# A change to a kernel

A Trainium2 kernel in raw Bass. Each change is traced through the code before it is run; then its result is given, and at the end why.

## The inputs

The reference program's inputs, by name, type and shape:

~~~text
x: float32 [1, 128, 512]
ctx_2048: float32 [1, 12544, 512]
L0_xattn_ln_w: float32 [512]
L0_xattn_ln_b: float32 [512]
L0_xattn_wq: float32 [2048, 512]
L0_xattn_wq_scale: float32 []
L0_xattn_q_in_scale: float32 [512]
L0_xattn_wqx: float32 [2048, 512]
L0_xattn_wqx_scale: float32 []
L0_xattn_qx_in_scale: float32 [512]
L0_xattn_wk: float32 [1024, 512]
L0_xattn_wk_scale: float32 []
L0_xattn_k_in_scale: float32 [512]
L0_xattn_wv: float32 [1024, 512]
L0_xattn_wv_scale: float32 []
L0_xattn_v_in_scale: float32 [512]
L0_xattn_w_kv_x: float32 [2048, 512]
L0_xattn_qln_w: float32 [128]
L0_xattn_qln_b: float32 [128]
L0_xattn_kln_w: float32 [128]
L0_xattn_kln_b: float32 [128]
L0_xattn_qxln_w: float32 [128]
L0_xattn_qxln_b: float32 [128]
L0_xattn_kxln_w: float32 [128]
L0_xattn_kxln_b: float32 [128]
L0_xattn_wproj: float32 [512, 4096]
L0_xattn_proj_w_scale: float32 []
L0_xattn_proj_in_scale: float32 []
L0_xattn_proj_smooth: float32 [4096]
L0_attn_ln_g: float32 [512]
L0_attn_ln_b: float32 [512]
L0_attn_Wq: float32 [512, 512]
L0_attn_bq: float32 [512]
L0_attn_Wk: float32 [512, 512]
L0_attn_bk: float32 [512]
L0_attn_Wv: float32 [512, 512]
L0_attn_bv: float32 [512]
L0_attn_Wo: float32 [512, 512]
L0_attn_bo: float32 [512]
L0_ffn_wg: float32 [32, 512]
L0_ffn_w1: float32 [32, 512, 192]
L0_ffn_v1: float32 [32, 512, 192]
L0_ffn_w2: float32 [32, 192, 512]
~~~

## The kernel

This version passes the check below. Parts that the changes do not touch are left out, as marked.

~~~python
from contextlib import ExitStack
import concourse.bass as bass
from concourse import mybir
ALU = mybir.AluOpType
ACT = mybir.ActivationFunctionType
AX = mybir.AxisListType.X
F32 = mybir.dt.float32
F16 = mybir.dt.float16
BF16 = mybir.dt.bfloat16
I32 = mybir.dt.int32
P = 128
T = 128
C = 512
NC = C // P
D = 128
NH = 16
G = 8
HPG = NH // G
S_CTX = 12544
TILES = 7
BLK = TILES * P
NBLK = S_CTX // BLK
HALF = BLK // 2
EPS = 1e-5
FP8_MAX = 448.0
W_UP = 256.0
V_UP = 16.0
Q_UP = 16.0
P_UP = 4096.0
UNITS = [(0, 1), (2, 3), (4, 5), (6,)]
TURNS = [(0, 4), (4, 7)]
SH = 16
SD = C // SH
E = 32
K_TOP = 8
F = 192
SLOTS = 8
BIG = 1e30
COLS = {}
# ... lines 40 to 46 left out
N_COLS = _at
SCALARS = ("wq", "wqx", "wk", "wv", "proj_w", "proj_in")
ROWS = 2 * C + len(SCALARS)
def build(nc, x, ctxT, wqT, wqxT, wkT, wvT, wkvT, wprojT, cols_in, rows_in, Wq, Wk, Wv, Wo, wgT, w1v1, w2, out):
    with ExitStack() as ctx:
        named = {}
        def sem(name):
            if name not in named:
                named[name] = ctx.enter_context(nc.semaphore(name))
            return named[name]
# ... lines 57 to 59 left out
        class Place:
            def __init__(self, at):
                self.at = at
            def put(self, name, shape, dt):
                n = size[dt]
                for k in shape[1:]:
                    n *= k
                t = nc.alloc_sbuf_tensor_at(name, shape, dt, offset=self.at)
                self.at += (n + 31) // 32 * 32
                assert self.at <= limit, (name, self.at, limit)
                return t
        small = Place((base0 + 31) // 32 * 32)
        ident = small.put("ident", [P, P], F32)
        causal = small.put("causal", [P, P], F32)
        cols = small.put("cols", [P, N_COLS], F32)
        rcp_in = small.put("rcp_in", [P, 4 * NC + 2 * NH], F32)
# ... lines 76 to 81 left out
        mx = small.put("mx", [P, NH], F32)
        nmx = small.put("nmx", [P, NH], F32)
        den = small.put("den", [P, NH], F32)
        rden = small.put("rden", [P, NH], F32)
        pscale = small.put("pscale", [P, 1], F32)
# ... lines 87 to 96 left out
        lsum = small.put("lsum", [P, NH], F32)
        xs = small.put("xs", [P, C], F32)
        slot_x = Place(small.at)
        def expert_slot(place, k):
            return (place.put(f"w1v1_{k}", [P, NC, 2 * F], F32), place.put(f"w2a_{k}", [P, C], F32),
                    place.put(f"w2b_{k}", [P, C], F32))
# ... lines 103 to 116 left out
        wproj_s = Place(b0).put("wproj_s", [P, 2 * NH, C], F32)
# ... lines 118 to 121 left out
        pm = Place(m0)
        coreq = pm.put("coreq", [P, NH, T], F32)
# ... lines 124 to 126 left out
        m1 = pm.at
        ctx_hl = pm.put("ctx_hl", [P, 2, NC, BLK], F16)
        kn = pm.put("kn", [P, 2, BLK], F32)
        khT = pm.put("khT", [P, 2, 2, BLK], F16)
        vhl = pm.put("vhl", [P, 4, 2, BLK], F16)
        kfull = pm.put("kfull", [P, BLK], F32)
        pr = pm.put("pr", [P, 2, BLK], F32)
        prT = pm.put("prT", [P, 2, 2, BLK], F16)
        acc = pm.put("acc", [P, NH, D], F32)
        pa = Place(m1)
        wqx_s = pa.put("wqx_s", [P, NC, NH * D], F32)
        y_bf = pa.put("y_bf", [P, 4 * NC, T], BF16)
        y_f = pa.put("y_f", [P, 4 * NC, T], F32)
        y_c = pa.put("y_c", [P, 4 * NC, T], F32)
        q_sb = pa.put("q_sb", [P, NH, D], F32)
        qT = pa.put("qT", [P, NH, T], F32)
        xq = y_c
        lnT = pa.put("lnT", [P, NC, T], F32)
        xn = pa.put("xn", [P, C], F32)
        pd = Place(m0 + NH * T * 4)
        sw = [pd.put(f"sw{k}", [P, NC, C], F32) for k in range(4)]
        assert pd.at <= m0 + NH * T * 4 + 32768
        pd = Place(m1)
        xoutq = pd.put("xoutq", [P, NH, T], F32)
        z_f = pd.put("z_f", [P, NH, T], F32)
        z_c = pd.put("z_c", [P, NH, T], F32)
        z_bf = pd.put("z_bf", [P, NH, T], BF16)
        assert pd.at <= m1 + (2 * NC * BLK * 2 + 2 * BLK * 4 + 4 * BLK * 2 + 8 * BLK * 2)
        slots_a = [expert_slot(Place(m0 + NH * T * 4 + 32768), 0)]
        pd = Place(m1 + (2 * NC * BLK * 2 + 2 * BLK * 4 + 4 * BLK * 2 + 8 * BLK * 2))
        a_xn = pd.put("a_xn", [P, C], F32)
        a_xT = pd.put("a_xT", [P, NC, T], F32)
        a_QT = pd.put("a_QT", [P, NC, T], F32)
        a_KT = pd.put("a_KT", [P, NC, T], F32)
        a_V = pd.put("a_V", [P, C], F32)
        a_o = pd.put("a_o", [P, C], F32)
        a_oT = pd.put("a_oT", [P, NC, T], F32)
        wg_s = pd.put("wg_s", [P, NC, E], F32)
        gate = pd.put("gate", [P, E], F32)
# ... lines 166 to 171 left out
        pd = Place(m1)
        a_P = pd.put("a_P", [P, 4, NC, T], F32)
# ... lines 174 to 176 left out
        SLOT_AFTER = ["context", "context", "proj", "proj", "proj", "proj", "proj", "proj"]
        ps = ctx.enter_context(nc.psum_tensor("ps", [P, 8, 512], F32))
        KV, TT, SS, OO = 0, 2, 5, 7
        def col(name, k=0):
            return cols[:, COLS[name][0] + k:COLS[name][0] + k + 1]
        def scalar(name):
            k = 2 * C + SCALARS.index(name)
            return rows[:, k:k + 1]
        def count(b, g, per_step, k):
            return b * (G * per_step) + (g * per_step + k)
        def on(b, g, k):
            return (b, g + k) if g + k < G else (b + 1, g + k - G)
        block = ctx.enter_context(nc.Block())
        @block.sync
        def _(sp):
            sp.dma_start(xs[:, :], x).then_inc(sem("x_in"), 16)
            sp.dma_start(cols[:, :], cols_in).then_inc(sem("cols_in"), 16)
            sp.dma_start(rows[:, :], rows_in.partition_broadcast(P)).then_inc(sem("rows_in"), 16)
# ... lines 195 to 198 left out
            ctx_view = ctxT.rearrange("(c p) t -> p c t", p=P)
            sp.dma_start(ctx_s[:, :, :], ctx_view[:, :, 0:BLK]).then_inc(sem("ctx_in"), 16)
            sp.wait_ge(sem("kproj_mm"), 2)
            sp.wait_ge(sem("vproj_mm"), 2)
            sp.dma_start(wkv_s[:, :, :], wkvT.rearrange("(c p) n -> p c n", p=P)).then_inc(sem("wkv_in"), 16)
            sp.wait_ge(sem("own_pv_mm"), 4)
            sp.wait_ge(sem("wkv_lo"), NC)
            sp.dma_start(wproj_s[:, :, :], wprojT.rearrange("(c p) n -> p c n", p=P)).then_inc(sem("wproj_in"), 16)
            with sp.Fori(0, NBLK - 1) as b:
                sp.wait_ge(sem("ctx_split"), b * TILES + TILES)
                sp.dma_start(ctx_s[:, :, :], ctx_view[:, :, bass.ds(b * BLK + BLK, BLK)]).then_inc(sem("ctx_in"), 16)
            def load_expert(slot, e):
                w13, wa, wb = slots[slot]
                s = sem(f"expert_in{slot}")
                sp.dma_start(w13[:, :, :], w1v1[e].rearrange("(c p) f -> p c f", p=P)).then_inc(s, 16)
                sp.dma_start(wa[:, :], w2[e][0:P, :]).then_inc(s, 16)
                sp.dma_start(wb[0:F - P, :], w2[e][P:F, :]).then_inc(s, 16)
            sp.wait_ge(sem("kv_mm"), NBLK * G * len(UNITS))
            for k, w in enumerate((Wq, Wk, Wv, Wo)):
                sp.dma_start(sw[k][:, :, :], w.rearrange("(c p) n -> p c n", p=P)).then_inc(sem(f"sw{k}_in"), 16)
            load_expert(0, 0)
            sp.wait_ge(sem("o_done"), NBLK * NH + 1)
            sp.dma_start(wg_s[:, :, :], wgT.rearrange("(c p) n -> p c n", p=P)).then_inc(sem("wg_in"), 16)
            sp.wait_ge(sem("proj_mm"), 1)
            for slot in range(1, SLOTS):
                load_expert(slot, slot)
# ... lines 225 to 237 left out
        def _(pe):
            def transposes(dst_bank, src, n, signal, group=4):
                for k in range(n):
                    mm = pe.transpose(ps[:, dst_bank + k // group, (k % group) * P:(k % group + 1) * P], src(k), ident[:, :])
                    if k % group == group - 1 or k == n - 1:
                        mm.then_inc(sem(signal), 1)
            def project(bank, xT, w, n_blocks, signal):
                for n in range(n_blocks):
                    for c in range(NC):
                        mm = pe.matmul(ps[:, bank + n, :], xT[:, c, :], w[:, c, n * 512:(n + 1) * 512],
                                       start=(c == 0), stop=(c == NC - 1))
                    mm.then_inc(sem(signal), 1)
            pe.wait_ge(sem("ident"), 1)
# ... lines 251 to 286 left out
            pe.wait_ge(sem("core"), 1)
            transposes(0, lambda k: q_sb[:, k, :], NH, "coreT_mm")
            def kv_unit(b, g, u, in_block=None):
                if g == 0:
                    pe.wait_ge(sem("ctx_split"), b * TILES + (UNITS[u][-1] + 1))
                first = isinstance(b, int) and b == 0 and g == 0 and u < 2
                if not first:
                    pe.wait_ge(sem("k_norm"), count(b, g, 4, u - 1))
                for i, t in enumerate(UNITS[u]):
                    o = ps[:, KV + u % 2, i * 2 * D:(i + 1) * 2 * D]
                    for c in range(NC):
                        for xp, wp in ((0, 0), (0, 1), (1, 0)):
                            mm = pe.matmul(o, ctx_hl[:, xp, c, t * P:(t + 1) * P], w_hl[:, wp, c, g, :],
                                           start=(c == 0 and xp + wp == 0), stop=(c == NC - 1 and xp == 1))
                mm.then_inc(sem("kv_mm"), 1)
            def k_turn(b, g, ring_full=True):
                pe.wait_ge(sem("k_norm"), count(b, g, 4, 4))
                for j, (t0, t1) in enumerate(TURNS):
                    if j == 1 and ring_full:
                        pe.wait_ge(sem("p_lo"), count(b, g - 2, 4, 3))
                    for t in range(t0, t1):
                        mm = pe.transpose(ps[:, TT + 1 + j, (t - t0) * P:(t - t0 + 1) * P], kn[:, g % 2, t * P:(t + 1) * P], ident[:, :])
                    mm.then_inc(sem("k_turn_mm"), 1)
            def scores(b, g, h):
                head = g * HPG + h
                if h == 0:
                    pe.wait_ge(sem("k_lo"), count(b, g, 2, 2))
                else:
                    pe.wait_ge(sem("probs"), count(b, g, 2, 1))
                for qp, kp in ((0, 0), (0, 1), (1, 0)):
                    for half in range(2):
                        mm = pe.matmul(ps[:, SS + half, 0:HALF], qx_hl[:, qp, head, :],
                                       khT[:, g % 2, kp, half * HALF:(half + 1) * HALF],
                                       start=(qp + kp == 0), stop=(qp == 1), skip_group_check=True)
                mm.then_inc(sem("scores_mm"), 1)
            def p_turn(b, g, h, keys_turned):
                pe.wait_ge(sem("probs"), count(b, g, 2, h + 1))
                for j, (t0, t1) in enumerate(TURNS):
                    bank = TT + (2 * h + j) % 3
                    if keys_turned and h != j:
                        pe.wait_ge(sem("k_full"), count(b, g + 1, 2, h + 1))
                    if (h, j) == (1, 1):
                        pe.wait_ge(sem("p_lo"), count(b, g, 4, 1))
                    for t in range(t0, t1):
                        mm = pe.transpose(ps[:, bank, (t - t0) * P:(t - t0 + 1) * P], pr[:, h, t * P:(t + 1) * P], ident[:, :])
                    mm.then_inc(sem("p_turn_mm"), 1)
            def outputs(b, g, h):
                pe.wait_ge(sem("p_lo"), count(b, g, 4, 2 * h + 2))
                if h == 0:
                    pe.wait_ge(sem("v_lo"), count(b, g, 4, 4))
                pe.wait_ge(sem("o_done"), count(b, g, 2, h + 1))
                for t in range(TILES):
                    for pp, vp in ((0, 0), (0, 1), (1, 0)):
                        mm = pe.matmul(ps[:, OO, 0:D], prT[:, h, pp, t * P:(t + 1) * P], vhl[:, g % 4, vp, t * P:(t + 1) * P],
                                       start=(t == 0 and pp + vp == 0), stop=(t == TILES - 1 and pp == 1))
                mm.then_inc(sem("pv_mm"), 1)
            def step(b, g, last):
                ahead = G - g if last else NBLK * G
                scores(b, g, 1)
                p_turn(b, g, 0, ahead > 1)
                if ahead > 2:
                    kv_unit(*on(b, g, 2), 1)
                    kv_unit(*on(b, g, 2), 2)
                p_turn(b, g, 1, ahead > 1)
                outputs(b, g, 0)
                if ahead > 2:
                    kv_unit(*on(b, g, 2), 3)
                if ahead > 1:
                    scores(*on(b, g, 1), 0)
                if ahead > 3:
                    kv_unit(*on(b, g, 3), 0)
                if ahead > 2:
                    k_turn(b, g + 2)
                outputs(b, g, 1)
            pe.wait_ge(sem("wkv_hi"), NC)
            pe.wait_ge(sem("wkv_lo"), NC)
            pe.wait_ge(sem("coreT"), 2 * NH)
            for g in range(2):
                for u in range(len(UNITS)):
                    kv_unit(0, g, u)
            k_turn(0, 0, ring_full=False)
            pe.wait_ge(sem("qx_hl"), 2)
            scores(0, 0, 0)
            kv_unit(0, 2, 0)
            pe.wait_ge(sem("k_full"), 2)
            k_turn(0, 1, ring_full=False)
            with pe.Fori(0, NBLK - 1) as b:
                for g in range(G):
                    step(b, g, False)
            for g in range(G):
                step(NBLK - 1, g, True)
            pe.wait_ge(sem("xout"), 1)
            transposes(0, lambda k: acc[:, k, :], NH, "xoutT_mm")
            pe.wait_ge(sem("wproj_in"), 16)
            for c in range(NH):
                pe.matmul(ps[:, 4, :], coreq[:, c, :], wproj_s[:, c, :], start=(c == 0), stop=False)
            pe.wait_ge(sem("xoutq"), 1)
            for c in range(NH):
                mm = pe.matmul(ps[:, 4, :], xoutq[:, c, :], wproj_s[:, NH + c, :], start=False, stop=(c == NH - 1))
            mm.then_inc(sem("proj_mm"), 1)
            pe.wait_ge(sem("a_xn"), 1)
            transposes(0, lambda k: a_xn[:, k * P:(k + 1) * P], NC, "a_xT_mm")
            pe.wait_ge(sem("a_xT"), NC)
            for k, (w, signal) in enumerate(((0, "a_QT_mm"), (1, "a_KT_mm"))):
                pe.wait_ge(sem(f"sw{w}_in"), 16)
                for m in range(NC):
                    for c in range(NC):
                        mm = pe.matmul(ps[:, 1 + k, m * T:(m + 1) * T], sw[w][:, c, m * P:(m + 1) * P], a_xT[:, c, :],
                                       start=(c == 0), stop=(c == NC - 1))
                mm.then_inc(sem(signal), 1)
            pe.wait_ge(sem("sw2_in"), 16)
            project(3, a_xT, sw[2], 1, "a_V_mm")
            pe.wait_ge(sem("a_QT"), NC)
            pe.wait_ge(sem("a_KT"), NC)
            for j in range(4):
                for m in range(NC):
                    mm = pe.matmul(ps[:, 4 + j, m * T:(m + 1) * T], a_QT[j * SD:(j + 1) * SD, m, :],
                                   a_KT[j * SD:(j + 1) * SD, m, :], start=True, stop=True)
                mm.then_inc(sem("a_scores_mm"), 1)
            pe.wait_ge(sem("a_probs"), SH)
            pe.wait_ge(sem("a_V"), 1)
            transposes(0, lambda k: a_P[:, k // 4, k % 4, :], SH, "a_PT_mm")
            pe.wait_ge(sem("a_PT"), 4)
            for k in range(SH):
                head = (k % 4) * 4 + k // 4
                mm = pe.matmul(ps[:, 4, head * SD:(head + 1) * SD], a_PT[:, k, :], a_V[:, head * SD:(head + 1) * SD],
                               start=True, stop=True)
            mm.then_inc(sem("a_pv_mm"), 1)
            pe.wait_ge(sem("a_o"), 1)
            transposes(0, lambda k: a_o[:, k * P:(k + 1) * P], NC, "a_oT_mm")
            pe.wait_ge(sem("a_oT"), 1)
            pe.wait_ge(sem("sw3_in"), 16)
            project(5, a_oT, sw[3], 1, "a_out_mm")
            pe.wait_ge(sem("e_xn"), 1)
            transposes(0, lambda k: a_xn[:, k * P:(k + 1) * P], NC, "e_xT_mm")
            pe.wait_ge(sem("e_xT"), 1)
            pe.wait_ge(sem("wg_in"), 16)
            for c in range(NC):
                mm = pe.matmul(ps[:, 1, 0:E], a_xT[:, c, :], wg_s[:, c, :], start=(c == 0), stop=(c == NC - 1))
            mm.then_inc(sem("logits_mm"), 1)
            pe.wait_ge(sem("gate"), 1)
            with pe.Fori(0, E // SLOTS) as it:
                def up(k):
                    pe.wait_ge(sem(f"expert_in{k}"), it * 48 + 48)
                    if k >= 2:
                        pe.wait_ge(sem("hid"), it * SLOTS + (k - 1))
                    for c in range(NC):
                        mm = pe.matmul(ps[:, 2 + k % 2, 0:2 * F], a_xT[:, c, :], slots[k][0][:, c, :],
                                       start=(c == 0), stop=(c == NC - 1))
                    mm.then_inc(sem("up_mm"), 1)
                def turn(k):
                    pe.wait_ge(sem("hid"), it * SLOTS + (k + 1))
                    if k >= 2:
                        pe.wait_ge(sem("hidT"), it * (2 * SLOTS) + (2 * k - 2))
                    pe.transpose(ps[:, 4 + k % 2, 0:T], hid[:, k % 2, 0:P], ident[:, :])
                    pe.transpose(ps[0:F - P, 4 + k % 2, T:2 * T], hid[:, k % 2, P:F], ident[:, :]).then_inc(sem("hid_turn_mm"), 1)
                def down(k):
                    pe.wait_ge(sem("hidT"), it * (2 * SLOTS) + (2 * k + 2))
                    pe.matmul(ps[:, 6, :], hidT[:, k % 2, 0, :], slots[k][1][:, :], start=(k == 0), stop=False)
                    pe.matmul(ps[:, 6, :], hidT[0:F - P, k % 2, 1, :], slots[k][2][0:F - P, :], start=False,
                              stop=(k == SLOTS - 1)).then_inc(sem("y_mm"), 1)
# ... lines 448 to 457 left out
        def _(act):
# ... lines 459 to 495 left out
            def v_high(b, g, u):
                act.wait_ge(sem("kv_mm"), count(b, g, 4, u + 1))
                n, t0 = len(UNITS[u]), UNITS[u][0]
                act.activation(vhl[:, g % 4, 0, t0 * P:(t0 + n) * P].rearrange("p (t d) -> p t d", d=D),
                               ps[:, KV + u % 2, 0:n * 2 * D].rearrange("p (t k d) -> p t k d", k=2, d=D)[:, :, 1, :], ACT.Copy,
                               scale=V_UP / W_UP).then_inc(sem("v_hi"), 1)
            def ctx_high(b, t):
                if t == 0:
                    act.wait_ge(sem("ctx_in"), b * 16 + 16)
                sl = slice(t * P, (t + 1) * P)
                act.activation(ctx_hl[:, 0, :, sl], ctx_s[:, :, sl], ACT.Copy).then_inc(sem("ctx_high"), 1)
            def k_affine(b, g, first=False):
                for j, (t0, t1) in enumerate(TURNS):
                    src = ps[:, TT + 1 + j, 0:(t1 - t0) * P]
                    act.wait_ge(sem("k_turn_mm"), count(b, g, 2, j + 1))
                    act.activation(khT[:, g % 2, 0, t0 * P:t1 * P], src, ACT.Identity, bias=col("kxln_b"),
                                   scale=col("kxln_w")).then_inc(sem("k_hi"), 1)
                    if not first:
                        act.wait_ge(sem("k_lo"), count(b, g, 2, j - 1))
                    act.activation(kfull[:, t0 * P:t1 * P], src, ACT.Identity, bias=col("kxln_b"),
                                   scale=col("kxln_w")).then_inc(sem("k_full"), 1)
            def exps(b, g, h):
                head = g * HPG + h
                act.wait_ge(sem("nm_new"), count(b, g, 2, h + 1))
                act.activation(pr[:, h, :].rearrange("p (a n) -> p a n", a=2), ps[:, SS:SS + 2, 0:HALF], ACT.Exp,
                               bias=nm_new[:, head:head + 1], scale=1.0 / Q_UP,
                               accum_out=rsum[:, head:head + 1]).then_inc(sem("probs"), 1)
                act.activation(alpha[:, head:head + 1], nm_old[:, head:head + 1], ACT.Exp, bias=nm_new[:, head:head + 1],
                               scale=-1.0).then_inc(sem("alpha"), 1)
            def p_high(b, g, h):
                for j, (t0, t1) in enumerate(TURNS):
                    act.wait_ge(sem("p_turn_mm"), count(b, g, 4, 2 * h + j + 1))
                    act.activation(prT[:, h, 0, t0 * P:t1 * P], ps[:, TT + (2 * h + j) % 3, 0:(t1 - t0) * P], ACT.Copy,
                                   scale=P_UP).then_inc(sem("p_hi"), 1)
            def step(b, g, last):
                ahead = G - g if last else NBLK * G
                split_on = g == G - 3 and not last
                def split(u):
                    if split_on:
                        act.wait_ge(sem("kv_mm"), count(b, G - 1, 4, u + 1))
                        for t in UNITS[u]:
                            ctx_high(b + 1, t)
                split(0)
                p_high(b, g, 0)
                exps(b, g, 1)
                if ahead > 2:
                    v_high(*on(b, g, 2), 1)
                    split(1)
                    v_high(*on(b, g, 2), 2)
                p_high(b, g, 1)
                split(2)
                if ahead > 2:
                    v_high(*on(b, g, 2), 3)
                split(3)
                if ahead > 1:
                    exps(*on(b, g, 1), 0)
                if ahead > 3:
                    v_high(*on(b, g, 3), 0)
                if ahead > 2:
                    k_affine(*on(b, g, 2))
# ... lines 556 to 560 left out
            k_affine(0, 0, first=True)
            exps(0, 0, 0)
            v_high(0, 2, 0)
            k_affine(0, 1)
            with act.Fori(0, NBLK - 1) as b:
                for g in range(G):
                    step(b, g, False)
            for g in range(G):
                step(NBLK - 1, g, True)
            act.wait_ge(sem("a_nmax"), 1)
            for k in range(SH):
                act.activation(a_P[:, k // 4, k % 4, :], a_P[:, k // 4, k % 4, :], ACT.Exp, bias=nmx[:, k:k + 1],
                               accum_out=den[:, k:k + 1]).then_inc(sem("a_probs"), 1)
            for n in range(4):
                act.wait_ge(sem("a_PT_mm"), n + 1)
                act.activation(a_PT[:, 4 * n:4 * n + 4, :], ps[:, n, :].rearrange("p (a d) -> p a d", d=T), ACT.Copy)\
                   .then_inc(sem("a_PT"), 1)
            act.wait_ge(sem("e_nmax"), 1)
            act.activation(gate[:, :], ps[:, 1, 0:E], ACT.Exp, bias=nmx[:, 0:1], accum_out=den[:, 0:1]).then_inc(sem("e_exp"), 1)
            with act.Fori(0, E // SLOTS) as it:
                for k in range(SLOTS):
# ... lines 582 to 586 left out
        def _(pool):
            links = [0]
            def link(ins):
                links[0] += 1
                ins.then_inc(sem("pool_link"), 1)
                pool.wait_ge(sem("pool_link"), links[0])
            link(pool.memset(ident[:, :], 0.0))
            pool.affine_select(out=ident[:, :], in_=ident[:, :], compare_op=ALU.not_equal, fill=1.0, base=0,
                               pattern=[[-1, P]], channel_multiplier=1).then_inc(sem("ident"), 1)
            link(pool.memset(causal[:, :], 0.0))
            pool.affine_select(out=causal[:, :], in_=causal[:, :], compare_op=ALU.is_ge, fill=-BIG, base=0,
                               pattern=[[-1, P]], channel_multiplier=1).then_inc(sem("causal"), 1)
            link(pool.memset(neghalf[:, :], -0.5))
            link(pool.memset(k_eps[:, :], EPS * W_UP * W_UP))
            def rstds(tag, n):
                pool.wait_ge(sem(f"var_{tag}"), 1)
                link(pool.tensor_scalar(vare[:, 0:n], mv[:, 0:n, 1], EPS, 1.0, ALU.add, ALU.mult))
                pool.tensor_tensor(rstd[:, 0:n], vare[:, 0:n], neghalf[:, 0:n], ALU.pow).then_inc(sem(f"rstd_{tag}"), 1)
# ... lines 605 to 609 left out
            def split_tile(b, t):
                sl = slice(t * P, (t + 1) * P)
                pool.wait_ge(sem("ctx_high"), b * TILES + (t + 1))
                pool.tensor_tensor(ctx_hl[:, 1, :, sl], ctx_s[:, :, sl], ctx_hl[:, 0, :, sl], ALU.subtract)\
                    .then_inc(sem("ctx_split"), 1)
            def k_rstd(b, g, u):
                n = len(UNITS[u])
                pool.wait_ge(sem("k_var"), count(b, g, 4, u + 1))
                pool.tensor_tensor(kvar[:, u % 2, 0:n], kmv[:, u % 2, 0:n, 1], k_eps[:, 0:n], ALU.add)\
                    .then_inc(sem("k_vare"), 1)
                pool.wait_ge(sem("k_vare"), count(b, g, 4, u + 1))
                pool.tensor_tensor(krstd[:, u % 2, 0:n], kvar[:, u % 2, 0:n], neghalf[:, 0:n], ALU.pow).then_inc(sem("k_rstd"), 1)
            def k_low(b, g):
                for j, (t0, t1) in enumerate(TURNS):
                    sl = slice(t0 * P, t1 * P)
                    pool.wait_ge(sem("k_full"), count(b, g, 2, j + 1))
                    pool.tensor_tensor(khT[:, g % 2, 1, sl], kfull[:, sl], khT[:, g % 2, 0, sl], ALU.subtract)\
                        .then_inc(sem("k_lo"), 1)
            def step(b, g, last):
                ahead = G - g if last else NBLK * G
                def split(u):
                    if g == G - 3 and not last:
                        for t in UNITS[u]:
                            split_tile(b + 1, t)
                split(0)
                if ahead > 2:
                    for u in range(1, len(UNITS)):
                        k_rstd(*on(b, g, 2), u)
                        split(u)
                if ahead > 3:
                    k_rstd(*on(b, g, 3), 0)
                if ahead > 2:
                    k_low(*on(b, g, 2))
# ... lines 643 to 658 left out
        def _(dve):
            links = [0]
            def link(ins):
                links[0] += 1
                ins.then_inc(sem("dve_link"), 1)
                dve.wait_ge(sem("dve_link"), links[0])
            def norm_row(tag, dst, src, signal=None):
                link(dve.bn_stats(stat[:, 0, :], src))
                dve.bn_aggr(mv[:, 0, :], stat[:, 0, :]).then_inc(sem(f"var_{tag}"), 1)
                dve.wait_ge(sem(f"var_{tag}"), 1)
                dve.wait_ge(sem(f"rstd_{tag}"), 1)
                ins = dve.tensor_scalar(dst, src, mv[:, 0, 0:1], rstd[:, 0:1], ALU.subtract, ALU.mult)
                if signal:
                    ins.then_inc(sem(signal), 1)
                else:
                    link(ins)
            def norm_heads(tag, src, n, signal):
                for h in range(n):
                    ins = dve.bn_stats(stat[:, h, :], src(h))
                link(ins)
                for h in range(n):
                    ins = dve.bn_aggr(mv[:, h, :], stat[:, h, :])
                ins.then_inc(sem(f"var_{tag}"), 1)
                dve.wait_ge(sem(f"var_{tag}"), 1)
                dve.wait_ge(sem(f"rstd_{tag}"), 1)
                for h in range(n):
                    ins = dve.tensor_scalar(src(h), src(h), mv[:, h, 0:1], rstd[:, h:h + 1], ALU.subtract, ALU.mult)
                ins.then_inc(sem(signal), 1)
            def round_fp8(y_bf_, y_f_, y_c_):
                link(dve.tensor_copy(y_f_, y_bf_))
                link(dve.tensor_scalar(y_c_.bitcast(I32), y_f_.bitcast(I32), 0x7F800000, None, ALU.bitwise_and))
                link(dve.tensor_scalar(y_c_, y_c_, 2.0 ** -6, 1.5 * 2.0 ** 20, ALU.max, ALU.mult))
                link(dve.tensor_tensor(y_f_, y_f_, y_c_, ALU.add))
                return dve.tensor_tensor(y_f_, y_f_, y_c_, ALU.subtract)
# ... lines 693 to 716 left out
            link(dve.tensor_reduce(mx[:, :].rearrange("p (a b) -> p a b", a=4),
                                   ps[:, 4:8, :].rearrange("p a (b n) -> p a b n", b=4), AX, ALU.max))
            dve.tensor_scalar(nmx[:, :], mx[:, :], -D ** -0.5, None, ALU.mult).then_inc(sem("own_nmax"), 1)
            for n in range(4):
                dve.wait_ge(sem("qxhatT_mm"), n + 1)
# ... lines 722 to 739 left out
            ins.then_inc(sem("core"), 1)
            for h in range(NH):
                dve.wait_ge(sem("coreT_mm"), h // 4 + 1)
                dve.tensor_scalar(y_c[:, h, :], ps[:, h // 4, (h % 4) * T:(h % 4 + 1) * T], rcp_in[:, 4 * NC + h:4 * NC + h + 1],
                                  FP8_MAX, ALU.mult, ALU.min).then_inc(sem("coreT"), 1)
            dve.wait_ge(sem("coreT"), NH)
            link(dve.tensor_scalar(y_bf[:, :, :], y_c[:, :, :], -FP8_MAX, None, ALU.max))
            link(round_fp8(y_bf[:, :, :], y_f[:, :, :], y_c[:, :, :]))
            dve.tensor_copy(coreq[:, :, :], y_f[:, :, :]).then_inc(sem("coreT"), NH)
            dve.wait_ge(sem("coreT"), 2 * NH)
            dve.memset(nm_old[:, :], BIG)
            dve.memset(lsum[:, :], 0.0)
            dve.memset(acc[:, :, :], 0.0).then_inc(sem("o_done"), 1)
            dve.wait_ge(sem("o_done"), 1)
            def unit_out(b, g, u):
                n, t0 = len(UNITS[u]), UNITS[u][0]
                bank = ps[:, KV + u % 2, :]
                dve.wait_ge(sem("v_hi"), count(b, g, 4, u + 1))
                for i in range(n):
                    ins = dve.bn_stats(kstat[:, u % 2, i, :], bank[:, i * 2 * D:i * 2 * D + D])
                ins.then_inc(sem("k_stat"), 1)
                dve.wait_ge(sem("k_stat"), count(b, g, 4, u + 1))
                dve.scalar_tensor_tensor(
                    out=vhl[:, g % 4, 1, t0 * P:(t0 + n) * P].rearrange("p (t d) -> p t d", d=D),
                    in0=bank[:, 0:n * 2 * D].rearrange("p (t k d) -> p t k d", k=2, d=D)[:, :, 1, :], scalar=V_UP / W_UP,
                    in1=vhl[:, g % 4, 0, t0 * P:(t0 + n) * P].rearrange("p (t d) -> p t d", d=D),
                    op0=ALU.mult, op1=ALU.subtract).then_inc(sem("v_lo"), 1)
                for i in range(n):
                    ins = dve.bn_aggr(kmv[:, u % 2, i, :], kstat[:, u % 2, i, :])
                ins.then_inc(sem("k_var"), 1)
            def unit_norm(b, g, u):
                dve.wait_ge(sem("k_rstd"), count(b, g, 4, u + 1))
                dve.wait_ge(sem("k_var"), count(b, g, 4, u + 1))
                for i, t in enumerate(UNITS[u]):
                    ins = dve.tensor_scalar(kn[:, g % 2, t * P:(t + 1) * P], ps[:, KV + u % 2, i * 2 * D:i * 2 * D + D],
                                            kmv[:, u % 2, i, 0:1], krstd[:, u % 2, i:i + 1], ALU.subtract, ALU.mult)
                ins.then_inc(sem("k_norm"), 1)
            def row_max(b, g, h):
                head = g * HPG + h
                dve.wait_ge(sem("scores_mm"), count(b, g, 2, h + 1))
                dve.tensor_reduce(bmax[:, head:head + 1], ps[:, SS:SS + 2, 0:HALF], mybir.AxisListType.XY, ALU.max)\
                    .then_inc(sem("block_max"), 1)
                dve.wait_ge(sem("block_max"), count(b, g, 2, h + 1))
                dve.tensor_scalar(nm_new[:, head:head + 1], bmax[:, head:head + 1], -1.0 / Q_UP, nm_old[:, head:head + 1],
                                  ALU.mult, ALU.min).then_inc(sem("nm_new"), 1)
            def p_low(b, g, h):
                for j, (t0, t1) in enumerate(TURNS):
                    dve.wait_ge(sem("p_hi"), count(b, g, 4, 2 * h + j + 1))
                    dve.scalar_tensor_tensor(out=prT[:, h, 1, t0 * P:t1 * P],
                                             in0=ps[:, TT + (2 * h + j) % 3, 0:(t1 - t0) * P], scalar=P_UP,
                                             in1=prT[:, h, 0, t0 * P:t1 * P], op0=ALU.mult, op1=ALU.subtract)\
                        .then_inc(sem("p_lo"), 1)
            def carry(b, g, h):
                head = g * HPG + h
                dve.wait_ge(sem("pv_mm"), count(b, g, 2, h + 1))
                dve.wait_ge(sem("alpha"), count(b, g, 2, h + 1))
                dve.scalar_tensor_tensor(out=acc[:, head, :], in0=acc[:, head, :], scalar=alpha[:, head:head + 1],
                                         in1=ps[:, OO, 0:D], op0=ALU.mult, op1=ALU.add).then_inc(sem("o_done"), 1)
                dve.scalar_tensor_tensor(out=lsum[:, head:head + 1], in0=lsum[:, head:head + 1], scalar=alpha[:, head:head + 1],
                                         in1=rsum[:, head:head + 1], op0=ALU.mult, op1=ALU.add)
                dve.tensor_copy(nm_old[:, head:head + 1], nm_new[:, head:head + 1]).then_inc(sem("state"), 1)
            def step(b, g, last):
                ahead = G - g if last else NBLK * G
                row_max(b, g, 1)
                p_low(b, g, 0)
                if ahead > 2:
                    unit_out(*on(b, g, 2), 1)
                    unit_norm(*on(b, g, 2), 1)
                    unit_out(*on(b, g, 2), 2)
                p_low(b, g, 1)
                if ahead > 2:
                    unit_norm(*on(b, g, 2), 2)
                carry(b, g, 0)
                if ahead > 2:
                    unit_out(*on(b, g, 2), 3)
                if ahead > 1:
                    row_max(*on(b, g, 1), 0)
                if ahead > 2:
                    unit_norm(*on(b, g, 2), 3)
                if ahead > 3:
                    unit_out(*on(b, g, 3), 0)
                carry(b, g, 1)
                if ahead > 3:
                    unit_norm(*on(b, g, 3), 0)
            for g in range(2):
                for u in range(len(UNITS)):
                    unit_out(0, g, u)
                    unit_norm(0, g, u)
            row_max(0, 0, 0)
            unit_out(0, 2, 0)
            unit_norm(0, 2, 0)
            with dve.Fori(0, NBLK - 1) as b:
                for g in range(G):
                    step(b, g, False)
            for g in range(G):
                step(NBLK - 1, g, True)
            dve.wait_ge(sem("state"), NBLK * NH)
            link(dve.reciprocal(rden[:, :], lsum[:, :]))
            for h in range(NH):
                ins = dve.tensor_scalar(acc[:, h, :], acc[:, h, :], rden[:, h:h + 1], 1.0 / (V_UP * P_UP), ALU.mult, ALU.mult)
            ins.then_inc(sem("xout"), 1)
            for h in range(NH):
                dve.wait_ge(sem("xoutT_mm"), h // 4 + 1)
                k = 4 * NC + NH + h
                ins = dve.tensor_scalar(z_c[:, h, :], ps[:, h // 4, (h % 4) * T:(h % 4 + 1) * T], rcp_in[:, k:k + 1], FP8_MAX,
                                        ALU.mult, ALU.min)
            link(ins)
            link(dve.tensor_scalar(z_bf[:, :, :], z_c[:, :, :], -FP8_MAX, None, ALU.max))
            link(round_fp8(z_bf[:, :, :], z_f[:, :, :], z_c[:, :, :]))
            dve.tensor_copy(xoutq[:, :, :], z_f[:, :, :]).then_inc(sem("xoutq"), 1)
            link(dve.tensor_tensor(pscale[:, :], scalar("proj_in"), scalar("proj_w"), ALU.mult))
            dve.wait_ge(sem("proj_mm"), 1)
            link(dve.scalar_tensor_tensor(out=xs[:, :], in0=ps[:, 4, :], scalar=pscale[:, 0:1], in1=xs[:, :], op0=ALU.mult, op1=ALU.add))
            norm_row("a1", a_xn[:, :], xs[:, :])
            norm_row("a2", a_xn[:, :], a_xn[:, :], "a_xn")
            dve.wait_ge(sem("a_xT_mm"), 1)
            for c in range(NC):
                dve.tensor_scalar(a_xT[:, c, :], ps[:, 0, c * T:(c + 1) * T], col("ln_g2", c), col("ln_b2", c), ALU.mult, ALU.add)\
                    .then_inc(sem("a_xT"), 1)
            for k, (dst, mm, bias) in enumerate(((a_QT, "a_QT", "bq"), (a_KT, "a_KT", "bk"))):
                dve.wait_ge(sem(mm + "_mm"), 1)
                for m in range(NC):
                    dve.tensor_scalar(dst[:, m, :], ps[:, 1 + k, m * T:(m + 1) * T], col(bias, m), None, ALU.add)\
                        .then_inc(sem(mm), 1)
            dve.wait_ge(sem("a_V_mm"), 1)
            dve.tensor_tensor(a_V[:, :], ps[:, 3, :], rows[:, 0:C], ALU.add).then_inc(sem("a_V"), 1)
            dve.wait_ge(sem("causal"), 1)
            for j in range(4):
                dve.wait_ge(sem("a_scores_mm"), j + 1)
                for m in range(NC):
                    ins = dve.scalar_tensor_tensor(out=a_P[:, j, m, :], in0=ps[:, 4 + j, m * T:(m + 1) * T], scalar=SD ** -0.5,
                                                   in1=causal[:, :], op0=ALU.mult, op1=ALU.add)
            link(ins)
            link(dve.tensor_reduce(mx[:, :].rearrange("p (a b) -> p a b", a=4), a_P[:, :, :, :], AX, ALU.max))
            dve.tensor_scalar(nmx[:, :], mx[:, :], -1.0, None, ALU.mult).then_inc(sem("a_nmax"), 1)
            dve.wait_ge(sem("a_probs"), SH)
            link(dve.reciprocal(rden[:, :], den[:, :]))
            dve.wait_ge(sem("a_pv_mm"), 1)
            for k in range(SH):
                head = (k % 4) * 4 + k // 4
                ins = dve.tensor_scalar(a_o[:, head * SD:(head + 1) * SD], ps[:, 4, head * SD:(head + 1) * SD], rden[:, k:k + 1], None, ALU.mult)
            ins.then_inc(sem("a_o"), 1)
            dve.wait_ge(sem("a_oT_mm"), 1)
            dve.tensor_copy(a_oT[:, :, :], ps[:, 0, :].rearrange("p (c t) -> p c t", t=T)).then_inc(sem("a_oT"), 1)
# ... lines 884 to 890 left out
            link(dve.tensor_reduce(mx[:, 0:1], ps[:, 1, 0:E], AX, ALU.max))
            dve.tensor_scalar(nmx[:, 0:1], mx[:, 0:1], -1.0, None, ALU.mult).then_inc(sem("e_nmax"), 1)
            dve.wait_ge(sem("e_exp"), 1)
            link(dve.reciprocal(rden[:, 0:1], den[:, 0:1]))
# ... lines 895 to 899 left out
            link(dve.scalar_tensor_tensor(out=gate[:, :], in0=gate2[:, :], scalar=0.0, in1=gate[:, :], op0=ALU.is_lt, op1=ALU.mult))
            dve.tensor_scalar(gate[:, :], gate[:, :], rden[:, 0:1], None, ALU.mult).then_inc(sem("gate"), 1)
            dve.wait_ge(sem("gate"), 1)
            dve.memset(ysum[:, :], 0.0).then_inc(sem("ysum"), 1)
            with dve.Fori(0, E // SLOTS) as it:
                def turned(k):
                    dve.wait_ge(sem("hid_turn_mm"), it * SLOTS + (k + 1))
                    if k >= 2:
                        dve.wait_ge(sem("y_mm"), it * SLOTS + (k - 1))
                    dve.tensor_copy(hidT[:, k % 2, 0, :], ps[:, 4 + k % 2, 0:T]).then_inc(sem("hidT"), 1)
                    dve.tensor_copy(hidT[0:F - P, k % 2, 1, :], ps[0:F - P, 4 + k % 2, T:2 * T]).then_inc(sem("hidT"), 1)
# ... lines 911 to 921 left out
                dve.wait_ge(sem("ysum"), it + 1)
                dve.tensor_tensor(ysum[:, :], ps[:, 6, :], ysum[:, :], ALU.add).then_inc(sem("ysum"), 1)
            dve.wait_ge(sem("ysum"), E // SLOTS + 1)
            dve.tensor_tensor(xs[:, :], xs[:, :], ysum[:, :], ALU.add).then_inc(sem("final"), 1)
def kernel(**inputs):
    import numpy as np
# ... lines 928 to 930 left out
    def columns(v):
        return v.reshape(-1, P).T
# ... lines 933 to 950 left out
    args = [nc.dram_tensor(k, v.shape, mybir.dt.from_np(v.dtype), kind="ExternalInput").ap() for k, v in arrays.items()]
    args.append(nc.dram_tensor("out_0", (T, C), F32, kind="ExternalOutput").ap())
# ... lines 953 to 956 left out
~~~

## The check

Each version is built for the chip and then run in the instruction-level simulator with its race detector on. The run must end, and the outputs must be finite and agree with the reference within bounds. A version can fail by a data race, a semaphore race, a deadlock, NaN or inf, wrong values, a read of memory that it has not written, or a refusal by the build. The simulator fills memory that was never written with NaN and refuses most reads of bytes that still belong to an earlier tile.

## Change 1, to the kernel above

~~~diff
--- before.py
+++ after.py
@@ -133,6 +133,9 @@
         pr = pm.put("pr", [P, 2, BLK], F32)
         prT = pm.put("prT", [P, 2, 2, BLK], F16)
         acc = pm.put("acc", [P, NH, D], F32)
+        z_f = pm.put("z_f", [P, HPG, T], F32)
+        z_c = pm.put("z_c", [P, HPG, T], F32)
+        z_bf = pm.put("z_bf", [P, HPG, T], BF16)
         pa = Place(m1)
         wqx_s = pa.put("wqx_s", [P, NC, NH * D], F32)
         y_bf = pa.put("y_bf", [P, 4 * NC, T], BF16)
@@ -146,12 +149,6 @@
         pd = Place(m0 + NH * T * 4)
         sw = [pd.put(f"sw{k}", [P, NC, C], F32) for k in range(4)]
         assert pd.at <= m0 + NH * T * 4 + 32768
-        pd = Place(m1)
-        xoutq = pd.put("xoutq", [P, NH, T], F32)
-        z_f = pd.put("z_f", [P, NH, T], F32)
-        z_c = pd.put("z_c", [P, NH, T], F32)
-        z_bf = pd.put("z_bf", [P, NH, T], BF16)
-        assert pd.at <= m1 + (2 * NC * BLK * 2 + 2 * BLK * 4 + 4 * BLK * 2 + 8 * BLK * 2)
         slots_a = [expert_slot(Place(m0 + NH * T * 4 + 32768), 0)]
         pd = Place(m1 + (2 * NC * BLK * 2 + 2 * BLK * 4 + 4 * BLK * 2 + 8 * BLK * 2))
         a_xn = pd.put("a_xn", [P, C], F32)
@@ -336,10 +333,29 @@
                     pe.wait_ge(sem("v_lo"), count(b, g, 4, 4))
                 pe.wait_ge(sem("o_done"), count(b, g, 2, h + 1))
                 for t in range(TILES):
-                    for pp, vp in ((0, 0), (0, 1), (1, 0)):
-                        mm = pe.matmul(ps[:, OO, 0:D], prT[:, h, pp, t * P:(t + 1) * P], vhl[:, g % 4, vp, t * P:(t + 1) * P],
-                                       start=(t == 0 and pp + vp == 0), stop=(t == TILES - 1 and pp == 1))
+                    tile = slice(t * P, (t + 1) * P)
+                    pe.matmul(ps[:, OO, 0:2 * D].rearrange("p (a d) -> p a d", a=2), prT[:, h, 0, tile], vhl[:, g % 4, :, tile],
+                              start=(t == 0), stop=False)
+                    mm = pe.matmul(ps[:, OO, 0:D], prT[:, h, 1, tile], vhl[:, g % 4, 0, tile], start=False, stop=(t == TILES - 1))
                 mm.then_inc(sem("pv_mm"), 1)
+            def x_turn(g):
+                pe.wait_ge(sem("xout"), g + 1)
+                for h in range(HPG):
+                    mm = pe.transpose(ps[:, TT + 1, h * T:(h + 1) * T], acc[:, g * HPG + h, :], ident[:, :])
+                mm.then_inc(sem("x_turn_mm"), 1)
+            projected = [0]
+            def out_project(n):
+                for k in range(projected[0], min(projected[0] + n, 2 * NH)):
+                    if k == 0:
+                        pe.wait_ge(sem("k_norm"), NBLK * G * len(UNITS))
+                        pe.wait_ge(sem("wproj_in"), 16)
+                    if k >= NH and k % HPG == 0:
+                        pe.wait_ge(sem("xoutq"), (k - NH) // HPG + 1)
+                    mm = pe.matmul(ps[:, KV, :], coreq[:, k, :] if k < NH else acc[:, k - NH, :], wproj_s[:, k, :],
+                                   start=(k == 0), stop=(k == 2 * NH - 1))
+                    projected[0] = k + 1
+                if projected[0] == 2 * NH and n:
+                    mm.then_inc(sem("proj_mm"), 1)
             def step(b, g, last):
                 ahead = G - g if last else NBLK * G
                 scores(b, g, 1)
@@ -347,15 +363,23 @@
                 if ahead > 2:
                     kv_unit(*on(b, g, 2), 1)
                     kv_unit(*on(b, g, 2), 2)
+                if last and ahead <= 2:
+                    out_project(5)
                 p_turn(b, g, 1, ahead > 1)
                 outputs(b, g, 0)
                 if ahead > 2:
                     kv_unit(*on(b, g, 2), 3)
+                if last and g:
+                    x_turn(g - 1)
                 if ahead > 1:
                     scores(*on(b, g, 1), 0)
+                if last and ahead <= 2:
+                    out_project(8)
                 if ahead > 3:
                     kv_unit(*on(b, g, 3), 0)
                 if ahead > 2:
+                    if last and g:
+                        pe.wait_ge(sem("x_taken"), g)
                     k_turn(b, g + 2)
                 outputs(b, g, 1)
             pe.wait_ge(sem("wkv_hi"), NC)
@@ -375,15 +399,9 @@
                     step(b, g, False)
             for g in range(G):
                 step(NBLK - 1, g, True)
-            pe.wait_ge(sem("xout"), 1)
-            transposes(0, lambda k: acc[:, k, :], NH, "xoutT_mm")
-            pe.wait_ge(sem("wproj_in"), 16)
-            for c in range(NH):
-                pe.matmul(ps[:, 4, :], coreq[:, c, :], wproj_s[:, c, :], start=(c == 0), stop=False)
-            pe.wait_ge(sem("xoutq"), 1)
-            for c in range(NH):
-                mm = pe.matmul(ps[:, 4, :], xoutq[:, c, :], wproj_s[:, NH + c, :], start=False, stop=(c == NH - 1))
-            mm.then_inc(sem("proj_mm"), 1)
+            out_project(2 * NH - HPG - projected[0])
+            x_turn(G - 1)
+            out_project(HPG)
             pe.wait_ge(sem("a_xn"), 1)
             transposes(0, lambda k: a_xn[:, k * P:(k + 1) * P], NC, "a_xT_mm")
             pe.wait_ge(sem("a_xT"), NC)
@@ -403,9 +421,13 @@
                     mm = pe.matmul(ps[:, 4 + j, m * T:(m + 1) * T], a_QT[j * SD:(j + 1) * SD, m, :],
                                    a_KT[j * SD:(j + 1) * SD, m, :], start=True, stop=True)
                 mm.then_inc(sem("a_scores_mm"), 1)
-            pe.wait_ge(sem("a_probs"), SH)
-            pe.wait_ge(sem("a_V"), 1)
-            transposes(0, lambda k: a_P[:, k // 4, k % 4, :], SH, "a_PT_mm")
+            for j in range(4):
+                pe.wait_ge(sem("a_probs"), 4 * j + 4)
+                if j == 3:
+                    pe.wait_ge(sem("a_V"), 1)
+                for m in range(NC):
+                    mm = pe.transpose(ps[:, j, m * T:(m + 1) * T], a_P[:, j, m, :], ident[:, :])
+                mm.then_inc(sem("a_PT_mm"), 1)
             pe.wait_ge(sem("a_PT"), 4)
             for k in range(SH):
                 head = (k % 4) * 4 + k // 4
@@ -424,7 +446,6 @@
             for c in range(NC):
                 mm = pe.matmul(ps[:, 1, 0:E], a_xT[:, c, :], wg_s[:, c, :], start=(c == 0), stop=(c == NC - 1))
             mm.then_inc(sem("logits_mm"), 1)
-            pe.wait_ge(sem("gate"), 1)
             with pe.Fori(0, E // SLOTS) as it:
                 def up(k):
                     pe.wait_ge(sem(f"expert_in{k}"), it * 48 + 48)
@@ -567,8 +588,8 @@
                     step(b, g, False)
             for g in range(G):
                 step(NBLK - 1, g, True)
-            act.wait_ge(sem("a_nmax"), 1)
             for k in range(SH):
+                act.wait_ge(sem("a_nmax"), k // 4 + 1)
                 act.activation(a_P[:, k // 4, k % 4, :], a_P[:, k // 4, k % 4, :], ACT.Exp, bias=nmx[:, k:k + 1],
                                accum_out=den[:, k:k + 1]).then_inc(sem("a_probs"), 1)
             for n in range(4):
@@ -794,10 +815,31 @@
                 dve.wait_ge(sem("pv_mm"), count(b, g, 2, h + 1))
                 dve.wait_ge(sem("alpha"), count(b, g, 2, h + 1))
                 dve.scalar_tensor_tensor(out=acc[:, head, :], in0=acc[:, head, :], scalar=alpha[:, head:head + 1],
-                                         in1=ps[:, OO, 0:D], op0=ALU.mult, op1=ALU.add).then_inc(sem("o_done"), 1)
+                                         in1=ps[:, OO, 0:D], op0=ALU.mult, op1=ALU.add).then_inc(sem("o_part"), 1)
                 dve.scalar_tensor_tensor(out=lsum[:, head:head + 1], in0=lsum[:, head:head + 1], scalar=alpha[:, head:head + 1],
                                          in1=rsum[:, head:head + 1], op0=ALU.mult, op1=ALU.add)
+                dve.wait_ge(sem("o_part"), count(b, g, 2, h + 1))
+                dve.tensor_tensor(acc[:, head, :], ps[:, OO, D:2 * D], acc[:, head, :], ALU.add).then_inc(sem("o_done"), 1)
                 dve.tensor_copy(nm_old[:, head:head + 1], nm_new[:, head:head + 1]).then_inc(sem("state"), 1)
+            def x_scale(g):
+                heads = slice(g * HPG, (g + 1) * HPG)
+                dve.wait_ge(sem("state"), count(NBLK - 1, g, 2, 2))
+                link(dve.reciprocal(rden[:, heads], lsum[:, heads]))
+                for h in range(g * HPG, (g + 1) * HPG):
+                    ins = dve.tensor_scalar(acc[:, h, :], acc[:, h, :], rden[:, h:h + 1], 1.0 / (V_UP * P_UP), ALU.mult, ALU.mult)
+                ins.then_inc(sem("xout"), 1)
+            def x_quantise(g):
+                heads = slice(g * HPG, (g + 1) * HPG)
+                dve.wait_ge(sem("x_turn_mm"), g + 1)
+                for h in range(HPG):
+                    k = 4 * NC + NH + g * HPG + h
+                    ins = dve.tensor_scalar(z_c[:, h, :], ps[:, TT + 1, h * T:(h + 1) * T], rcp_in[:, k:k + 1], FP8_MAX,
+                                            ALU.mult, ALU.min)
+                ins.then_inc(sem("x_taken"), 1)
+                dve.wait_ge(sem("x_taken"), g + 1)
+                link(dve.tensor_scalar(z_bf[:, :, :], z_c[:, :, :], -FP8_MAX, None, ALU.max))
+                link(round_fp8(z_bf[:, :, :], z_f[:, :, :], z_c[:, :, :]))
+                dve.tensor_copy(acc[:, heads, :], z_f[:, :, :]).then_inc(sem("xoutq"), 1)
             def step(b, g, last):
                 ahead = G - g if last else NBLK * G
                 row_max(b, g, 1)
@@ -809,11 +851,15 @@
                 p_low(b, g, 1)
                 if ahead > 2:
                     unit_norm(*on(b, g, 2), 2)
+                if last and g:
+                    x_scale(g - 1)
                 carry(b, g, 0)
                 if ahead > 2:
                     unit_out(*on(b, g, 2), 3)
                 if ahead > 1:
                     row_max(*on(b, g, 1), 0)
+                if last and g:
+                    x_quantise(g - 1)
                 if ahead > 2:
                     unit_norm(*on(b, g, 2), 3)
                 if ahead > 3:
@@ -833,23 +879,11 @@
                     step(b, g, False)
             for g in range(G):
                 step(NBLK - 1, g, True)
-            dve.wait_ge(sem("state"), NBLK * NH)
-            link(dve.reciprocal(rden[:, :], lsum[:, :]))
-            for h in range(NH):
-                ins = dve.tensor_scalar(acc[:, h, :], acc[:, h, :], rden[:, h:h + 1], 1.0 / (V_UP * P_UP), ALU.mult, ALU.mult)
-            ins.then_inc(sem("xout"), 1)
-            for h in range(NH):
-                dve.wait_ge(sem("xoutT_mm"), h // 4 + 1)
-                k = 4 * NC + NH + h
-                ins = dve.tensor_scalar(z_c[:, h, :], ps[:, h // 4, (h % 4) * T:(h % 4 + 1) * T], rcp_in[:, k:k + 1], FP8_MAX,
-                                        ALU.mult, ALU.min)
-            link(ins)
-            link(dve.tensor_scalar(z_bf[:, :, :], z_c[:, :, :], -FP8_MAX, None, ALU.max))
-            link(round_fp8(z_bf[:, :, :], z_f[:, :, :], z_c[:, :, :]))
-            dve.tensor_copy(xoutq[:, :, :], z_f[:, :, :]).then_inc(sem("xoutq"), 1)
+            x_scale(G - 1)
+            x_quantise(G - 1)
             link(dve.tensor_tensor(pscale[:, :], scalar("proj_in"), scalar("proj_w"), ALU.mult))
             dve.wait_ge(sem("proj_mm"), 1)
-            link(dve.scalar_tensor_tensor(out=xs[:, :], in0=ps[:, 4, :], scalar=pscale[:, 0:1], in1=xs[:, :], op0=ALU.mult, op1=ALU.add))
+            link(dve.scalar_tensor_tensor(out=xs[:, :], in0=ps[:, KV, :], scalar=pscale[:, 0:1], in1=xs[:, :], op0=ALU.mult, op1=ALU.add))
             norm_row("a1", a_xn[:, :], xs[:, :])
             norm_row("a2", a_xn[:, :], a_xn[:, :], "a_xn")
             dve.wait_ge(sem("a_xT_mm"), 1)
@@ -866,12 +900,12 @@
             dve.wait_ge(sem("causal"), 1)
             for j in range(4):
                 dve.wait_ge(sem("a_scores_mm"), j + 1)
-                for m in range(NC):
-                    ins = dve.scalar_tensor_tensor(out=a_P[:, j, m, :], in0=ps[:, 4 + j, m * T:(m + 1) * T], scalar=SD ** -0.5,
-                                                   in1=causal[:, :], op0=ALU.mult, op1=ALU.add)
-            link(ins)
-            link(dve.tensor_reduce(mx[:, :].rearrange("p (a b) -> p a b", a=4), a_P[:, :, :, :], AX, ALU.max))
-            dve.tensor_scalar(nmx[:, :], mx[:, :], -1.0, None, ALU.mult).then_inc(sem("a_nmax"), 1)
+                strip = slice(4 * j, 4 * j + 4)
+                link(dve.scalar_tensor_tensor(out=a_P[:, j, :, :], in0=ps[:, 4 + j, :].rearrange("p (m t) -> p m t", t=T),
+                                              scalar=SD ** -0.5, in1=causal[:, :].unsqueeze(1).to_broadcast([P, NC, T]),
+                                              op0=ALU.mult, op1=ALU.add))
+                link(dve.tensor_reduce(mx[:, strip], a_P[:, j, :, :], AX, ALU.max))
+                dve.tensor_scalar(nmx[:, strip], mx[:, strip], -1.0, None, ALU.mult).then_inc(sem("a_nmax"), 1)
             dve.wait_ge(sem("a_probs"), SH)
             link(dve.reciprocal(rden[:, :], den[:, :]))
             dve.wait_ge(sem("a_pv_mm"), 1)
~~~

### Trace

1. Hunks in order.
 - SBUF: `z_f`, `z_c`, `z_bf` shrink to HPG heads and move after `acc`; `xoutq` goes.
 - `outputs`: two matmuls per tile instead of three, one writing `ps[:, OO, 0:2*D]`.
 - PE: `x_turn` (bank TT+1 = 3; waits `xout`, signals `x_turn_mm`) and `out_project` (bank KV = 0, `proj_mm`), called from `step`; a wait on `x_taken` before `k_turn`. The serial tail is removed.
 - PE: `a_P` transposes per strip; the `gate` wait is removed.
 - ACT: `a_nmax` waited per strip.
 - DVE: `carry` takes two adds with `o_part`; `x_scale`, `x_quantise` are added; the projection is read from bank 0; the softmax of scores goes by strips.

2. Space. From m1: ctx_hl 14336, kn 7168, khT 7168, vhl 14336 (sum 43008), kfull 3584, pr 7168, prT 7168, acc 8192 gives 69120. The z buffers add 1024+1024+512, ending at 71680. The `pa` overlay already reaches 32768+4096+4*8192+2*2048 = 73728, so the maximum does not grow. `a_xn` onward begins at 43008; printed tensors through `gate` take 14976 bytes, inside kfull/pr/prT and below `acc` at 60928. Lines 166 to 171 are left out. Each z buffer is written by `x_quantise` before it is read.

3. `outputs` arithmetic. t=0, start=True writes 256 columns: hi*vhi in 0:128, hi*vlo in 128:256. The second matmul adds lo*vhi into 0:128 without start. Over t=0..6 both halves accumulate; the one start clears bank 7's bits, as the Trainium skill's PSUM page describes. Columns D:2D never receive a stop; that page says the stop flag has no effect on the chip. What a group check thinks of it is not printed; a residual doubt.

4. `carry`. `o_part` is reached at `count(b, g, 2, h + 1)`: the first carry waits 1 after its own increment, the last 224 of 224. The second add reads one PSUM input and one SBUF input, legal for VectorE. `o_done` still gains one per head after the memset's 1, now after the last read of bank 7. The next `outputs` waits on that count, so bank 7 closes; the sync queue's 225 is also still reached.

5. `x_scale(g-1)`, last block. It waits `state` at `count(NBLK-1, g-1, 2, 2)`, raised after both heads' `acc` and `lsum` updates; `link` covers `rden`. `xout` counts 1..8 and `x_turn(g)` waits g+1. `x_quantise` overwrites `acc` only after `x_turn_mm`, so the transposes have read it. `xoutq` counts 1..8.

6. `out_project`. Step 6 issues k=0..4 and 5..12; step 7 issues 13..17 and 18..25; the tail 26..29, then 30..31. k=0 waits `k_norm` 14*8*4 = 448, after every reader of bank 0. k=16 waits `xoutq` 1, k=24 waits 5 (quantised at DVE step 5), k=28 waits 7 (`x_turn(6)` is earlier in PE step 7), k=30 waits 8, after `x_turn(7)`. No circular wait; `proj_mm` fires once.

7. Bank 3 before `x_turn`. `p_turn(g,0)` wrote bank TT+(0+1)%3 = 3 for j=1. `outputs(b, g, 0)` waits `p_lo` at 4g+2 within the block, so both readers of that tile are finished before `x_turn(g-1)` writes. This side holds.

8. Bank 3 after `x_turn`. The reader is `x_quantise(g-1)`, which raises `x_taken` to g. For g=1..5, `pe.wait_ge(sem("x_taken"), g)` stands before `k_turn`, whose j=0 rewrites bank 3. At g=6 `ahead` is 2, so neither that wait nor `k_turn` runs. Who next writes bank 3 after `x_turn(5)`? `p_turn(13, 7, 0, False)` at j=1, in step 7. Is it ordered after `x_quantise(5)`?

9. PE waits between those two points:
 - `scores(7,0)` waits `k_lo`.
 - `out_project(8)` covers k=5..12, with no wait.
 - `outputs(6,1)` waits `p_lo` of step 6 and `o_done` at 13*16+14, met by `carry(6,0)`.
 - `scores(7,1)` and `p_turn(7,0)` wait `probs` for head 0 of g=7.
 - At j=1, `if keys_turned and h != j` is false because `ahead > 1` is false.

 On DVE the order in step 6 is `p_low(6,1)`, `x_scale(5)`, `carry(6,0)`, `row_max(7,0)`, `x_quantise(5)`, `carry(6,1)`. `probs` follows `exps(7,0)`, which follows `nm_new` from `row_max(7,0)`: still ahead of `x_quantise(5)`. Every wait is met by DVE work before the read. So the transposes into `ps[:, 3, 0:384]` and the two reads of `ps[:, 3, 0:256]` have no edge between them; DVE may be late and lose data or share the bank with PE. The skill's PSUM page makes any two engines on one bank and quadrant a conflict.

10. Could `k=16` close it? It waits only `xoutq` 1, and is issued after `p_turn(7,0)`. It does not. Step 6's own `p_turn(6,0)` j=1 is closed: `keys_turned` is true and `k_turn(7)` waited `x_taken` 5. `x_turn(7)` after `x_turn(6)` closes through `xout` 8, which follows `x_quantise(6)` on the in-order DVE queue.

11. Attention strips. `a_nmax` 1..4 and `a_probs` 4, 8, 12, 16 match. Banks 0 to 2 were read before `a_QT`/`a_KT` finished; bank 3 waits `a_V`. Without the `gate` wait, the first two `up`s write banks 2 and 3, whose ACT readers finished by `a_PT` 4; bank 1, with the logits, is untouched by printed code. Lines 448 to 457 are left out.

12. Forecast. The missing edge at g=6 to 7 on bank 3 depends on no hidden line and appears in the last block every run. Timing usually favours the DVE read, but a detector that follows semaphores should report it. Second, less likely, is a group-check complaint over the partly stopped group in bank 7. A data race is expected.

Verdict before the run: it fails with a data race (chance of passing: 8 in 100).

### Result

The version failed with a data race.

~~~text
PsumBankConflict: PSUM bank conflict (core 0): PE WRITE(ps) and the earlier DVE READ(ps) both use PSUM bank 3, partitions 0-31, and nothing orders them: the earlier instruction is DVE instruction #4864 and engine PE is only synchronized with DVE instructions through #4862.
Prior Instruction I-6684 : DVE TensorScalarPtr out=[dt.float32@z_c_117_set+128:[[256, 128], [1, 128]]] in=[dt.float32@ps_set+1664:[[4096, 128], [1, 128]], dt.float32@rcp_in_52_set+43:[[48, 128], [1, 1]], 448] op0=AluOpType.mult reverse0=False op1=AluOpType.min reverse1=False apply_transpose=False is_tensor_scalar_addr=False is_scalar_tensor_tensor=False is_tensor_tensor_scan=False negate_second_output=False  update:S[x_taken]++1
Current Instruction I-3343 :  PE Matmult out=[dt.float32@ps_set+1536:[[4096, 128], [1, 128]]] in=[dt.float32@ident_49_set:[[128, 128], [1, 128]], dt.float32@pr_113_set+512:[[1792, 128], [1, 128]]] start_tensor_calc=True stop_tensor_calc=True is_transpose=True tile_size=(128, 128) tile_position=(0, 0) 
~~~

## Trying a fix

Steps 8 and 9 found it. `rcp_in_52_set+43` and `ps_set+1664` place DVE #4864 in `x_quantise(5)`, head 1; `pr_113_set+512` into `ps_set+1536` is `p_turn(13, 7, 0, False)`, j=1, t=4. PE knew DVE through #4862, `row_max(7,0)`. A repair can supply the wait for `x_taken` 6 that the skipped `k_turn` branch omits.

~~~diff
--- before.py
+++ after.py
@@ -360,4 +360,6 @@
                 ahead = G - g if last else NBLK * G
                 scores(b, g, 1)
+                if last and ahead == 1:
+                    pe.wait_ge(sem("x_taken"), g - 1)
                 p_turn(b, g, 0, ahead > 1)
                 if ahead > 2:
~~~

At g=7 the wait asks for 6, raised by the second bank 3 read of `x_quantise(5)`. That read needs only `x_turn(5)` and `scores(7,0)`, both earlier on PE, so no cycle forms. Increments 7 and 8 need later PE turns and follow the wait. The unfinished group in bank 7 was executed many times before the stop. The remaining risk lies in code not yet run: the rest of the projection, the strips, and expert overlays on left-out lines after the removed `gate` wait. Chance of passing: 84 in 100.

The patched version passed the check.

The run confirms the wait: the patched version passes, though it was not run on a chip. The patch cures the fault. The wait also holds back `p_turn`'s j=0 transposes into bank 2, an overlap given up. "That read needs only `x_turn(5)` and `scores(7,0)`" is false: in DVE order it also follows `carry(6,0)`, which needs `outputs(6,0)`, earlier on PE too. The printed code shows no other place to mend.

## Why change 1 failed

The rule that decides the case is that two engines may use one PSUM bank and quadrant only in order. It comes from the message and the Trainium skill's PSUM page. Before the change no transposes of `acc` ran inside the steps; they came after all of them, so bank 3 had no such reader there. A chip would be exposed: overlap raises `PSUM_COLLISION` and corrupts reads. How often they overlap was not run.

The trace in hindsight. Steps 8 and 9 decided it, and both hold: they name the bank, the g=5 read and the step 7 writer. Recounted: 73728 and 71680 bytes, `o_done` 222 for `outputs(6,1)`, `k_norm` 448, and the `out_project` ranges all hold.

The second doubt, a group-check complaint about the partly stopped group in bank 7 (steps 3 and 12), is settled for this check: the patched version keeps those matmuls and passes. Step 10's closure of `x_turn(7)` agrees with the code, and the patched version passes with no further wait there. Steps 2 and 11 partly rested on left-out lines, as they said.

To carry over. When work on a PSUM bank is moved into a pipelined loop, find the bank's next writer in each of the last steps too, and check that it is ordered after the new reader, by its own wait or through others: a wait placed under the same condition as an earlier writer vanishes when that writer is skipped.
